# Filler matmuls on the tensor engine across the routing part of the expert stage and the start of the attention stage

A Trainium2 kernel in raw Bass, reviewed for correctness before it was run.

## The reference

~~~python
import numpy as np
import jax
import jax.numpy as jnp
def _softmax(x, axis=-1):
    return jax.nn.softmax(x, axis=axis)
def _gelu(x):
    return jax.nn.gelu(x, approximate=True)
def _silu(x):
    return jax.nn.silu(x)
def _sigmoid(x):
    return jax.nn.sigmoid(x)
def _layernorm(x, axis=-1, eps=1e-05):
    m = jnp.mean(x, axis=axis, keepdims=True)
    v = jnp.var(x, axis=axis, keepdims=True)
    return (x - m) / jnp.sqrt(v + eps)
def _scatter_add(tgt, idx, src, axis=0):
    return tgt.at[idx].add(src)
def _segment_sum(src, seg, n):
    return jax.ops.segment_sum(src, seg, n)
kernel_name = 'mk_macaron_d2_jaxref_r8_de271d'
def setup_inputs(seed: int=0):
    np.random.seed(seed)
    _w = jnp.asarray
    def _L0_attn_setup():
        import math
        import jax, jax.numpy as jnp
        import numpy as np
        B, S, D, H = (2, 256, 256, 16)
        HD = D // H
        ROPE_BASE = 10000.0
        def _rope_cos_sin(seqlen, dim):
            inv_freq = 1.0 / ROPE_BASE ** (jnp.arange(0, dim, 2, dtype=jnp.float32) / dim)
            t = jnp.arange(seqlen, dtype=jnp.float32)
            freqs = jnp.outer(t, inv_freq)
            return (jnp.cos(freqs), jnp.sin(freqs))
        key = jax.random.key(seed)
        k0, k1, k2 = jax.random.split(key, 3)
        return {'x': jax.random.normal(k0, (B, S, D), dtype=jnp.float32), 'Wqkv': jax.random.normal(k1, (D, 3 * D), dtype=jnp.float32) * 0.02, 'bqkv': jnp.zeros((3 * D,), dtype=jnp.float32), 'Wout': jax.random.normal(k2, (D, D), dtype=jnp.float32) * 0.02, 'bout': jnp.zeros((D,), dtype=jnp.float32)}
    _L0_attn_in = _L0_attn_setup()
    def _L0_ffn_setup():
        import jax, jax.numpy as jnp
        import numpy as np
        NUM_EXPERTS = 8
        TOP_K = 2
        key = jax.random.key(seed)
        ks = jax.random.split(key, 7)
        B, S, H, I, E = (4, 256, 256, 256, NUM_EXPERTS)
        sc = 0.02
        return {'hidden_states': jax.random.normal(ks[0], (B, S, H), dtype=jnp.float32), 'gate_w': jax.random.normal(ks[1], (E, H), dtype=jnp.float32) * sc, 'gate_b': jax.random.normal(ks[2], (E,), dtype=jnp.float32) * sc, 'w1': jax.random.normal(ks[3], (E, 2 * I, H), dtype=jnp.float32) * sc, 'b1': jax.random.normal(ks[4], (E, 2 * I), dtype=jnp.float32) * sc, 'w2': jax.random.normal(ks[5], (E, H, I), dtype=jnp.float32) * sc, 'b2': jax.random.normal(ks[6], (E, H), dtype=jnp.float32) * sc}
    _L0_ffn_in = _L0_ffn_setup()
    def _L1_attn_setup():
        import math
        import jax, jax.numpy as jnp
        import numpy as np
        HID = 256
        H = 16
        HKV = 8
        D = HID // H
        F = D
        SEQ = 256
        BATCH = 2
        THETA = 10000.0
        def _rotate_half(x):
            x1, x2 = (x[..., :x.shape[-1] // 2], x[..., x.shape[-1] // 2:])
            return jnp.concatenate((-x2, x1), axis=-1)
        def _softmax_kernel(x, R):
            n = jnp.sqrt(jnp.sum(x * x, axis=-1, keepdims=True))
            x = x / jnp.maximum(n, 1e-06)
            p = jnp.einsum('...d,ed->...e', x, R)
            feats = jnp.concatenate([jnp.sin(p), jnp.cos(p)], axis=-1)
            return feats / math.sqrt(F)
        key = jax.random.key(seed)
        ks = jax.random.split(key, 10)
        s = lambda k, shape, scale=0.02: jax.random.normal(k, shape, dtype=jnp.float32) * scale
        return {'hidden_states': jax.random.normal(ks[0], (BATCH, SEQ, HID), dtype=jnp.float32), 'Wq': s(ks[1], (HID, HID)), 'bq': s(ks[2], (HID,)), 'Wk': s(ks[3], (HKV * D, HID)), 'bk': s(ks[4], (HKV * D,)), 'Wv': s(ks[5], (HKV * D, HID)), 'bv': s(ks[6], (HKV * D,)), 'Wo': s(ks[7], (HID, HID)), 'bo': s(ks[8], (HID,)), 'rand_matrix': jax.random.normal(ks[9], (F // 2, D), dtype=jnp.float32)}
    _L1_attn_in = _L1_attn_setup()
    def _L1_ffn_setup():
        import jax, jax.numpy as jnp
        import numpy as np
        B, S, D, H = (4, 256, 256, 1024)
        def fwht(x):
            orig_shape = x.shape
            n = orig_shape[-1]
            x = x.reshape(-1, n)
            h = 1
            while h < n:
                xb = x.reshape(-1, n // (2 * h), 2, h)
                a = xb[:, :, 0, :]
                b = xb[:, :, 1, :]
                x = jnp.stack([a + b, a - b], axis=2).reshape(-1, n)
                h *= 2
            scale = jnp.asarray(1.0 / np.sqrt(n), dtype=x.dtype)
            return (x * scale).reshape(orig_shape)
        key = jax.random.key(seed)
        kx, k1, k2, k3 = jax.random.split(key, 4)
        x = jax.random.normal(kx, (B, S, D), dtype=jnp.float32)
        W1 = jax.random.normal(k1, (H, D), dtype=jnp.float32) * (1.0 / np.sqrt(D))
        W2 = jax.random.normal(k2, (D, H), dtype=jnp.float32) * (1.0 / np.sqrt(H))
        W3 = jax.random.normal(k3, (H, D), dtype=jnp.float32) * (1.0 / np.sqrt(D))
        return {'x': x, 'W1': W1, 'W2': W2, 'W3': W3}
    _L1_ffn_in = _L1_ffn_setup()
    _d = {'L0_attn_x': _L0_attn_in['x'], 'L0_attn_Wqkv': _L0_attn_in['Wqkv'], 'L0_attn_bqkv': _L0_attn_in['bqkv'], 'L0_attn_Wout': _L0_attn_in['Wout'], 'L0_attn_bout': _L0_attn_in['bout'], 'L0_ffn_gate_w': _L0_ffn_in['gate_w'], 'L0_ffn_gate_b': _L0_ffn_in['gate_b'], 'L0_ffn_w1': _L0_ffn_in['w1'], 'L0_ffn_b1': _L0_ffn_in['b1'], 'L0_ffn_w2': _L0_ffn_in['w2'], 'L0_ffn_b2': _L0_ffn_in['b2'], 'L1_attn_Wq': _L1_attn_in['Wq'], 'L1_attn_bq': _L1_attn_in['bq'], 'L1_attn_Wk': _L1_attn_in['Wk'], 'L1_attn_bk': _L1_attn_in['bk'], 'L1_attn_Wv': _L1_attn_in['Wv'], 'L1_attn_bv': _L1_attn_in['bv'], 'L1_attn_Wo': _L1_attn_in['Wo'], 'L1_attn_bo': _L1_attn_in['bo'], 'L1_attn_rand_matrix': _L1_attn_in['rand_matrix'], 'L1_ffn_W1': _L1_ffn_in['W1'], 'L1_ffn_W2': _L1_ffn_in['W2'], 'L1_ffn_W3': _L1_ffn_in['W3']}
    _x0 = _d['L0_attn_x']
    _d['L0_attn_x'] = jax.random.normal(jax.random.fold_in(jax.random.key(seed), 1), (4, 512, 256), dtype=_x0.dtype)
    del _x0
    return _d
def reference(L0_attn_x, L0_attn_Wqkv, L0_attn_bqkv, L0_attn_Wout, L0_attn_bout, L0_ffn_gate_w, L0_ffn_gate_b, L0_ffn_w1, L0_ffn_b1, L0_ffn_w2, L0_ffn_b2, L1_attn_Wq, L1_attn_bq, L1_attn_Wk, L1_attn_bk, L1_attn_Wv, L1_attn_bv, L1_attn_Wo, L1_attn_bo, L1_attn_rand_matrix, L1_ffn_W1, L1_ffn_W2, L1_ffn_W3):
    def _L0_attn_ref(x, Wqkv, bqkv, Wout, bout):
        import math
        import jax, jax.numpy as jnp
        import numpy as np
        B, S, D, H = (2, 256, 256, 16)
        HD = D // H
        ROPE_BASE = 10000.0
        def _rope_cos_sin(seqlen, dim):
            inv_freq = 1.0 / ROPE_BASE ** (jnp.arange(0, dim, 2, dtype=jnp.float32) / dim)
            t = jnp.arange(seqlen, dtype=jnp.float32)
            freqs = jnp.outer(t, inv_freq)
            return (jnp.cos(freqs), jnp.sin(freqs))
        b, s, d = x.shape
        hd = d // H
        qkv = (x @ Wqkv + bqkv).reshape(b, s, 3, H, hd)
        q, k, v = (qkv[:, :, 0], qkv[:, :, 1], qkv[:, :, 2])
        cos, sin = _rope_cos_sin(s, hd)
        c = cos[:, None, :]
        si = sin[:, None, :]
        def rot(t):
            t1, t2 = jnp.split(t.astype(jnp.float32), 2, axis=-1)
            return jnp.concatenate([t1 * c - t2 * si, t1 * si + t2 * c], axis=-1).astype(x.dtype)
        q = rot(q)
        k = rot(k)
        scale = 1.0 / math.sqrt(hd)
        scores = jnp.einsum('bthd,bshd->bhts', q, k * scale)
        causal_mask = jnp.triu(jnp.full((s, s), -10000.0, dtype=scores.dtype), 1)
        attn = jax.nn.softmax(scores + causal_mask, axis=-1)
        ctx = jnp.einsum('bhts,bshd->bthd', attn, v).reshape(b, s, d)
        return ctx @ Wout + bout
    def _L0_ffn_ref(hidden_states, gate_w, gate_b, w1, b1, w2, b2):
        import jax, jax.numpy as jnp
        import numpy as np
        NUM_EXPERTS = 8
        TOP_K = 2
        B, S, H = hidden_states.shape
        x = hidden_states.reshape(-1, H)
        logits = x @ gate_w.T + gate_b
        top_vals, top_idx = jax.lax.top_k(logits, TOP_K)
        routing = jax.nn.softmax(top_vals.astype(jnp.float32), axis=-1).astype(x.dtype)
        out = jnp.zeros_like(x)
        E = w1.shape[0]
        for e in range(E):
            h = x @ w1[e].T + b1[e]
            x_glu = h[:, 0::2]
            x_lin = h[:, 1::2]
            y = x_glu * jax.nn.sigmoid(1.702 * x_glu) * (x_lin + 1.0)
            ye = y @ w2[e].T + b2[e]
            we = jnp.sum(routing * (top_idx == e), axis=-1)
            out = out + ye * we[:, None]
        return out.reshape(B, S, H)
    def _L1_attn_ref(hidden_states, Wq, bq, Wk, bk, Wv, bv, Wo, bo, rand_matrix):
        import math
        import jax, jax.numpy as jnp
        import numpy as np
        HID = 256
        H = 16
        HKV = 8
        D = HID // H
        F = D
        SEQ = 256
        BATCH = 2
        THETA = 10000.0
        def _rotate_half(x):
            x1, x2 = (x[..., :x.shape[-1] // 2], x[..., x.shape[-1] // 2:])
            return jnp.concatenate((-x2, x1), axis=-1)
        def _softmax_kernel(x, R):
            n = jnp.sqrt(jnp.sum(x * x, axis=-1, keepdims=True))
            x = x / jnp.maximum(n, 1e-06)
            p = jnp.einsum('...d,ed->...e', x, R)
            feats = jnp.concatenate([jnp.sin(p), jnp.cos(p)], axis=-1)
            return feats / math.sqrt(F)
        b, s, _ = hidden_states.shape
        q = (hidden_states @ Wq.T + bq).reshape(b, s, H, D).transpose(0, 2, 1, 3)
        k = (hidden_states @ Wk.T + bk).reshape(b, s, HKV, D).transpose(0, 2, 1, 3)
        v = (hidden_states @ Wv.T + bv).reshape(b, s, HKV, D).transpose(0, 2, 1, 3)
        inv_freq = 1.0 / THETA ** (jnp.arange(0, D, 2, dtype=jnp.float32) / D)
        freqs = jnp.arange(s, dtype=jnp.float32)[:, None] * inv_freq[None, :]
        emb = jnp.concatenate((freqs, freqs), axis=-1)
        cos = jnp.cos(emb)[None, None, :, :]
        sin = jnp.sin(emb)[None, None, :, :]
        q = q * cos + _rotate_half(q) * sin
        k = k * cos + _rotate_half(k) * sin
        rep = H // HKV
        k = jnp.repeat(k, rep, axis=1)
        v = jnp.repeat(v, rep, axis=1)
        qp = _softmax_kernel(q, rand_matrix)
        kp = _softmax_kernel(k, rand_matrix)
        kv = jnp.einsum('bhsf,bhsd->bsfd', kp, v)
        out = jnp.einsum('bhsf,bsfd->bhsd', qp, kv)
        out = out.reshape(b, s, HID)
        return out @ Wo.T + bo
    def _L1_ffn_ref(x, W1, W2, W3):
        import jax, jax.numpy as jnp
        import numpy as np
        B, S, D, H = (4, 256, 256, 1024)
        def fwht(x):
            orig_shape = x.shape
            n = orig_shape[-1]
            x = x.reshape(-1, n)
            h = 1
            while h < n:
                xb = x.reshape(-1, n // (2 * h), 2, h)
                a = xb[:, :, 0, :]
                b = xb[:, :, 1, :]
                x = jnp.stack([a + b, a - b], axis=2).reshape(-1, n)
                h *= 2
            scale = jnp.asarray(1.0 / np.sqrt(n), dtype=x.dtype)
            return (x * scale).reshape(orig_shape)
        up_gate = jnp.einsum('bsd,hd->bsh', x, W1)
        up_lin = jnp.einsum('bsd,hd->bsh', x, W3)
        hidden = jax.nn.silu(up_gate) * up_lin
        hidden = fwht(hidden)
        out = jnp.einsum('bsh,dh->bsd', hidden, W2)
        return out
    x = L0_attn_x
    x = x + 0.5 * _L0_ffn_ref(_layernorm(x, axis=-1), L0_ffn_gate_w, L0_ffn_gate_b, L0_ffn_w1, L0_ffn_b1, L0_ffn_w2, L0_ffn_b2)
    x = x + _L0_attn_ref(_layernorm(x, axis=-1), L0_attn_Wqkv, L0_attn_bqkv, L0_attn_Wout, L0_attn_bout)
    x = x + 0.5 * _L0_ffn_ref(_layernorm(x, axis=-1), L0_ffn_gate_w, L0_ffn_gate_b, L0_ffn_w1, L0_ffn_b1, L0_ffn_w2, L0_ffn_b2)
    x = x + 0.5 * _L1_ffn_ref(_layernorm(x, axis=-1), L1_ffn_W1, L1_ffn_W2, L1_ffn_W3)
    x = x + _L1_attn_ref(_layernorm(x, axis=-1), L1_attn_Wq, L1_attn_bq, L1_attn_Wk, L1_attn_bk, L1_attn_Wv, L1_attn_bv, L1_attn_Wo, L1_attn_bo, L1_attn_rand_matrix)
    x = x + 0.5 * _L1_ffn_ref(_layernorm(x, axis=-1), L1_ffn_W1, L1_ffn_W2, L1_ffn_W3)
    return x
_drawn_inputs = setup_inputs
def setup_inputs(seed=0):
    import zlib
    import numpy as np
    out = dict(_drawn_inputs(seed))
    spreads = {'L0_attn_bqkv': (0.0, 0.1), 'L0_attn_bout': (0.0, 0.1)}
    factors = {'L0_attn_Wqkv': 4.117,
     'L0_ffn_gate_b': 7.598,
     'L0_ffn_b1': 8.0,
     'L0_ffn_b2': 3.501,
     'L1_attn_bq': 8.0,
     'L1_attn_bk': 8.0,
     'L1_attn_bv': 8.0,
     'L1_attn_bo': 3.24}
    for name, (base, spread) in spreads.items():
        noise = np.random.default_rng([zlib.crc32(name.encode()), seed]).standard_normal(out[name].shape)
        drawn = base * np.exp(spread * noise) if base else spread * noise
        out[name] = jnp.asarray(drawn.astype(out[name].dtype))
    for name, factor in factors.items():
        out[name] = (out[name] * factor).astype(out[name].dtype)
    return out
~~~

## The kernel before

This version passed the check below.

Parts that the change does not touch are left out, as marked.

~~~python
from contextlib import ExitStack
import numpy as np
import concourse.bass as bass
from concourse import mybir
ALU = mybir.AluOpType
ACT = mybir.ActivationFunctionType
F32 = mybir.dt.float32
F32R = mybir.dt.float32r
U32 = mybir.dt.uint32
I32 = mybir.dt.int32
AX_X = mybir.AxisListType.X
P = 128
BATCH, SEQ, D = 4, 512, 256
TOKENS = BATCH * SEQ
TILES = TOKENS // P
BATCH_P = P // BATCH
BT = SEQ // P
KC = D // P
EPS = 1e-5
E, I = 8, 256
IC = I // P
HID = 1024
HC = HID // P
H, HD = 16, 16
HALF = HD // 2
HKV = 8
MASK = -10000.0
SK = 64
NB = 2 * -(-((2 * TOKENS + E * (P - 1)) // P) // 2)
PAIRS = NB // 2
REAL = 2 * TOKENS
LO_ROW = 32
ROUND_P = 1.5 * 2.0 ** 23 * P
REC_W1 = KC * 2 * I
REC_W2 = IC * D
REC = REC_W1 + REC_W2 + 2 * IC
# ... lines 37 to 40 left out
class Semaphores:
# ... lines 42 to 44 left out
    def __call__(self, name):
        self.held.append(self.nc.alloc_semaphore(name=f"{self.tag}_{name}"))
# ... lines 47 to 50 left out
class Norm:
    def __init__(self, nc, sem, g, tag, slots):
# ... lines 53 to 60 left out
        self.hi_done = s("hi_done")
        self.lo_done = s("lo_done")
    def slot(self, b):
        return b % self.slots if isinstance(b, int) else 0
# ... lines 65 to 91 left out
    def turn(self, pe, b, banks):
        nc, g, q = self.nc, self.g, self.slot(b)
        pe.wait_ge(self.xn_done, b + 1)
        if not isinstance(b, int) or b >= self.slots:
            pe.wait_ge(self.lo_done, b - self.slots + 1)
        for k in range(KC):
            for i in range(BT):
# ... lines 99 to 105 left out
    def low(self, dve, b, banks, xt_hi, xt_lo):
        dve.wait_ge(self.hi_done, b + 1)
        self.nc.vector.tensor_tensor(xt_lo, self.g.ps[:, banks:banks + KC, :], f32(xt_hi),
                                     ALU.subtract).then_inc(self.lo_done, 1)
def program(nc, ins, out):
    with ExitStack() as ctx:
        sb = lambda n, shape, dt=F32: ctx.enter_context(nc.sbuf_tensor(n, shape, dt))
        sem = lambda n: ctx.enter_context(nc.semaphore(n))
        g = Shared()
        g.ps = ctx.enter_context(nc.psum_tensor("ps", [P, 8, 512], F32))
        g.x = sb("x", [P, TILES, D])
        g.turned_dram = [nc.dram_tensor(f"x_turned{n}", (TOKENS, D), F32, kind="Internal").ap() for n in range(2)]
# ... lines 118 to 123 left out
        g.rstd = sb("rstd", [P, BATCH, BT])
        g.ones = sb("ones", [P, P], F32R)
        g.strict = sb("strict", [P, P], F32R)
        g.column = sb("column", [P, P])
# ... lines 128 to 135 left out
        g.xn_dram = nc.dram_tensor("xn_rows", (TOKENS, D), F32, kind="Internal").ap()
        g.made_dram = nc.dram_tensor("made_rows", (REAL + NB * P, D), F32, kind="Internal").ap()
        x_dram = ins["x"].rearrange("b (t p) d -> p (b t) d", p=P)
        g.route = sb("route", [P, 2, TILES])
        g.back = nc.alloc_sbuf_tensor_at("back", [P, BATCH, 2, BT, D], F32, offset=nc.sbuf_base + 2 * 3 * D * 4)
        g.back_here = [sem(f"back_here{b}") for b in range(BATCH)]
        upper = lambda c, n, shape: [c.enter_context(nc.sbuf_tensor(f"{n}{q}", shape, F32R, side="right"))
                                     for q in range(2)]
        with ExitStack() as first:
            g.wqkv = upper(first, "wqkv", [P, KC, 3 * D])
            g.wout = upper(first, "wout", [P, KC, D])
            experts_stage(nc, g, ins, 0, x_dram)
            attention_stage(nc, g, ins)
        g.w1 = upper(ctx, "w1_", [P, KC, HID])
        one = KC * HID * 4
        ahead = lambda n, q, shape: nc.alloc_sbuf_tensor_at(f"{n}{q % 2}", shape, F32R, offset=nc.sbuf_top - (q + 1) * one)
        g.w3 = [ahead("w3_", q, [P, KC, HID]) for q in (0, 1)]
        g.w2 = [ahead("w2_", q, [P, HC, D]) for q in (2, 3)]
        experts_stage(nc, g, ins, 1, None)
        ctx.enter_context(nc.sbuf_tensor("w_space", [P, one], F32, side="right"))
        g.lqkv = upper(ctx, "lqkv", [P, KC, 2 * D])
        g.lout = upper(ctx, "lout", [P, KC, D])
        f = Shared()
        f.xn = sb("xn", [P, 2, BT, D])
        f.xt = [sb(f"xt{q}", [P, 2, KC, SEQ], F32R) for q in range(2)]
        f.bias = sb("bias", [P, 3])
        f.v_bias = sb("v_bias", [1, HKV * HD])
        f.one = sb("one", [1, P])
        f.bout = sb("lbout", [P, D])
        f.rope = [sb(f"rope{q}", [P, TILES, HD]) for q in range(2)]
        f.rope_wide = sb("rope_wide", [P, 2, BT, P // HD, HD])
        f.table = sb("table", [P, 2, 2, SEQ])
        f.between = sb("between", [P, 2, P // HD])
        f.head_ones = sb("head_ones", [P, P // HD])
        f.rand_blocks = sb("rand_blocks", [P, 2, P // HD * HALF])
        f.norm = Norm(nc, sem, g, "fea_norm", 2)
        f.next_norm = Norm(nc, sem, g, "had1_norm", 2)
        f.widened, f.tables_ps, f.tables_done = sem("widened"), sem("tables_ps"), sem("tables_done")
        hadamard_stage(nc, g, ins, 0, out, None, f)
        features_stage(nc, g, ins, f)
        hadamard_stage(nc, g, ins, 1, out, sem("stored"), f)
def by_tiles(rows, b):
    return rows.rearrange("(t p) d -> p t d", p=P)[:, b * BT:(b + 1) * BT, :]
def by_sixteens(rows):
    return rows.rearrange("(p a) d -> p a d", a=TILES)
def by_heads(rows, b):
    return rows[b * SEQ:(b + 1) * SEQ, :].rearrange("(h q) d -> q h d", h=TILES)
def load_back(sp, g, b):
    for r in range(2):
        sp.dma_start(g.back[:, b, r, :, :], by_tiles(g.made_dram[r * TOKENS:(r + 1) * TOKENS, :], b)) \
            .then_inc(g.back_here[b], 16)
def x_of(g):
    return lambda b: (lambda i: g.x[:, b * BT + i, :])
class Region:
    def __init__(self, nc, ctx, name, size):
        self.nc, self.name = nc, name
        self.base = self.at = nc.sbuf_base
        self.end = self.base + size
        ctx.enter_context(nc.sbuf_tensor(name, [P, size // 4], F32))
    def __call__(self, name, shape, dt=F32):
        tensor = self.nc.alloc_sbuf_tensor_at(f"{self.name}_{name}", shape, dt, offset=self.at)
        self.at += -(-4 * int(np.prod(shape[1:])) // 32) * 32
        assert self.at <= self.end, (self.name, name, self.at - self.end)
        return tensor
    def again(self):
        self.at = self.base
def constants(nc, pool, g, done):
    nc.gpsimd.memset(g.neg_half[:, :], -0.5)
    nc.gpsimd.memset(g.eps[:, :], EPS)
    nc.gpsimd.memset(f32(g.ones[:, :]), 1.0)
    exact = dict(allow_small_or_imprecise_dtypes=True)
    nc.gpsimd.iota(g.column[:, :], [[1, P]], base=0, channel_multiplier=0, **exact)
    nc.gpsimd.iota(g.blocks[:, :], [[P, NB]], base=0, channel_multiplier=0, **exact)
    nc.gpsimd.iota(g.token[:, :], [[TOKENS, 2], [P, TILES]], base=1, channel_multiplier=1, **exact)
    nc.gpsimd.iota(g.spare[:, :], [[P, NB]], base=REAL + 1, channel_multiplier=1, **exact)
    nc.gpsimd.iota(g.row[:, :], [[0, 1]], base=0, channel_multiplier=1, **exact)
    nc.gpsimd.iota(g.stand_in[:, :], [[0, NB]], base=1, channel_multiplier=1, **exact)
    nc.gpsimd.iota(g.ahead[:, :], [[1, P]], base=0, channel_multiplier=-1, **exact).then_inc(done, 1)
    pool.wait_ge(done, 1)
    nc.gpsimd.tensor_scalar(g.strict[:, :], g.ahead[:, :], 0.0, None, ALU.is_gt)
    nc.gpsimd.tensor_scalar(g.minus_low[:, :], g.row[:, :], float(LO_ROW), -1.0, ALU.is_ge, ALU.mult).then_inc(done, 1)
    pool.wait_ge(done, 2)
    nc.gpsimd.tensor_scalar(g.row_e[:, :], g.minus_low[:, :], float(LO_ROW), None, ALU.mult).then_inc(done, 1)
    pool.wait_ge(done, 3)
    nc.gpsimd.tensor_tensor(g.row_e[:, :], g.row_e[:, :], g.row[:, :], ALU.add).then_inc(done, 1)
def experts_stage(nc, g, ins, which, x_dram):
    with ExitStack() as ctx:
        tag = f"moe{which}"
        sb = lambda n, shape, dt=F32: ctx.enter_context(nc.sbuf_tensor(f"{tag}_{n}", shape, dt))
        sem = Semaphores(nc, ctx, tag)
        w = [sb(f"w{q}", [P, E, REC_W1 + REC_W2], F32R) for q in range(2)]
# ... lines 227 to 239 left out
        chosen = sb("chosen", [P, TILES, E], F32R)
        count = sb("count", [P, 4, E])
        pos = sb("pos", [P, 3, 2 * TILES])
        index = sb("index", [P, 2, NB], U32)
# ... lines 244 to 289 left out
        b1_here, b1_filled = sem("b1_here"), sem("b1_filled")
        pool_const, hi_split, lo_split, zeroed = sem("pool_const"), sem("hi_split"), sem("lo_split"), sem("zeroed")
        gate_split, logits_ready, logits_added = sem("gate_split"), sem("logits_ready"), sem("logits_added")
        gates_ps, gates_out, both_done = sem("gates_ps"), sem("gates_out"), sem("both_done")
        top_done, at_done = sem("top_done"), sem("at_done")
        routed, margin_done, route_done, chosen_done = (
            sem("routed"), sem("margin_done"), sem("route_done"), sem("chosen_done"))
        ranked, spread, tokens_ps, index_done, owner_done = (
            sem("ranked"), sem("spread"), sem("tokens_ps"), sem("index_done"), sem("owner_done"))
        b1_turned, b_hi, b_row = sem("b1_turned"), sem("b_hi"), sem("b_row")
        xn_stored = sem("xn_stored")
        gathered = [sem(f"gathered{s}") for s in range(2)]
        scattered = [sem(f"scattered{s}") for s in range(2)]
        x_turned, xhi_done, xlo_done, h_ready = sem("x_turned"), sem("xhi_done"), sem("xlo_done"), sem("h_ready")
        sig_done, gate_done, y_done, y_turned = sem("sig_done"), sem("gate_done"), sem("y_done"), sem("y_turned")
        yhi_done, ylo_done, o_ready, out_done = sem("yhi_done"), sem("ylo_done"), sem("o_ready"), sem("out_done")
        back_here = [sem(f"back_here{s}") for s in range(2)]
        combined = sem("combined")
        norm = Norm(nc, sem, g, "norm", BATCH)
        split = lambda t, name: [(t[0][:, k, :], t[1][:, k, :], ins[name][:, k, :]) for k in range(KC)]
        flat = lambda ap: ap.rearrange("p a n -> p (a n)")
        if which == 0:
            jobs = split(g.wqkv, "wqkv") + split(g.wout, "wout")
        else:
            jobs = [(flat(had_r[:, :, :]), later[:, 0:2 * P], flat(ins["had"]))]
# ... lines 315 to 323 left out
        Y_BANK, O_BANK = g.ps[:, 6, :], g.ps[:, 7, :]
# ... lines 325 to 327 left out
        def _(sp):
# ... lines 329 to 347 left out
            for b in range(BATCH):
                sp.wait_ge(norm.xn_done, b + 1)
                sp.dma_start(by_tiles(g.xn_dram[:, :], b), g.xn[:, b, :, :]).then_inc(xn_stored, 16)
                record(E // 2 + b)
            sp.wait_ge(owner_done, 1)
            for j, (hi, _, source) in enumerate(jobs):
                if j:
# ... lines 355 to 363 left out
            for b in range(BATCH if which == 1 else 0):
                if b >= 2:
                    sp.wait_ge(combined, 2 * (b - 1) + 1)
                for r in range(2):
                    sp.dma_start(back[:, b % 2, r, :, :], by_tiles(g.made_dram[r * TOKENS:(r + 1) * TOKENS, :], b)) \
                        .then_inc(back_here[b % 2], 16)
        @block.gpsimd
        def _(pool):
# ... lines 372 to 382 left out
            pool.wait_ge(xn_stored, 16 * BATCH)
            pool.wait_ge(index_done, 1)
            at = lambda q, n: bass.IndirectOffsetOnAxis(ap=index[:, q, n:n + 1], axis=0)
            def gather(j):
                if j >= 2:
                    pool.wait_ge(x_turned, j - 1)
                for i in range(2):
                    nc.gpsimd.indirect_dma_start(out=xs[:, j % 2, i, :], out_offset=None, in_=g.xn_dram[:, :],
                                                 in_offset=at(0, 2 * j + i)).then_inc(gathered[j % 2], 16)
            def scatter(j):
                pool.wait_ge(out_done, j + 1)
# ... lines 394 to 405 left out
        def _(pe):
# ... lines 407 to 409 left out
            def gates(b):
                pe.wait_ge(norm.lo_done, b + 1)
                if b >= 2:
                    pe.wait_ge(gates_out, b - 1)
                bank = g.ps[:, 2 + b % 2, :]
                nc.tensor.matmul(bank[0:2 * E, :], gate_r[:, 0, :, :].rearrange("p a e -> p (a e)"),
                                 xt[0][:, b % 2, 0, :], start=True, stop=False, skip_group_check=True)
                for k in range(KC):
                    nc.tensor.matmul(bank[0:E, :], gate_r[:, k, 0, :], xt[1][:, b % 2, k, :],
                                     start=False, stop=False, skip_group_check=True)
                nc.tensor.matmul(bank[0:2 * E, :], gate_r[:, 1, :, :].rearrange("p a e -> p (a e)"),
                                 xt[0][:, b % 2, 1, :], start=False, stop=True, skip_group_check=True) \
                    .then_inc(gates_ps, 1)
            def logits_of(b):
                pe.wait_ge(gates_out, b + 1)
                if b >= 2:
                    pe.wait_ge(logits_added, b - 1)
                for i in range(BT):
                    last = nc.tensor.matmul(g.ps[:, b % 2, i * E:(i + 1) * E], across[:, b % 2, i * P:(i + 1) * P],
                                            both[:, :], start=True, stop=True)
                last.then_inc(logits_ready, 1)
            norm.turn(pe, 0, 4)
            norm.turn(pe, 1, 6)
            gates(0)
            norm.turn(pe, 2, 4)
            gates(1)
            pe.wait_ge(both_done, 1)
            logits_of(0)
            norm.turn(pe, 3, 6)
            gates(2)
            logits_of(1)
            gates(3)
            logits_of(2)
            pe.wait_ge(b1_filled, 1)
            for q in range(2 * IC):
                last = nc.tensor.transpose(Y_BANK[:, q * P:(q + 1) * P], b1_src[:, q, :], g.ident[:, :])
            last.then_inc(b1_turned, 1)
            logits_of(3)
            pe.wait_ge(chosen_done, 1)
            by_expert = chosen[:, :, :].rearrange("p t e -> p e t")
            nc.tensor.matmul(g.ps[:, 2, 0:TILES * E], g.ones[:, :], by_expert, start=True, stop=True)
            nc.tensor.matmul(g.ps[:, 3, 0:TILES * E], g.strict[:, :], by_expert, start=True, stop=True) \
                .then_inc(ranked, 1)
            for r in range(2):
                pe.wait_ge(spread, r + 1)
                for n in range(r * TILES, (r + 1) * TILES):
                    last = nc.tensor.matmul(g.ps[:, 1, 0:NB], slot_row[:, n, :], slot_token[:, n, :],
                                            start=(n == 0), stop=(n == 2 * TILES - 1))
            last.then_inc(tokens_ps, 1)
            pe.wait_ge(lo_split, E)
            pe.wait_ge(b_row, 2)
            pe.wait_ge(owner_done, 1)
            def expert(n):
                return nc.tensor.value_load(owner_i[0:1, n:n + 1], min_val=0, max_val=E - 1)
            def turn(j):
                pe.wait_ge(gathered[j % 2], 32 * (j // 2 + 1))
                for i in range(2):
                    for k in range(KC):
                        last = nc.tensor.transpose(x_bank(j)[:, (i * KC + k) * P:(i * KC + k + 1) * P],
                                                   xs[:, j % 2, i, k * P:(k + 1) * P], g.ident[:, :])
                last.then_inc(x_turned, 1)
            def first(j):
                mine = [expert(2 * j + i) for i in range(2)]
                pe.wait_ge(xlo_done, j + 1)
                if j >= 2:
                    pe.wait_ge(y_done, j - 1)
                for i in range(2):
                    n = 2 * j + i
                    nc.tensor.matmul(h_bank(j, i), owner_row[:, n:n + 1].to_broadcast([P, P]), b1_row[:, :],
                                     start=True, stop=False)
                    for k in range(KC):
                        weight = lambda q: w[q][:, bass.ds(mine[i], 1), k * 2 * I:(k + 1) * 2 * I]
                        for a, c in ((0, 0), (1, 0), (0, 1)):
                            last = nc.tensor.matmul(h_bank(j, i), xb[a][:, j % 2, i, k, :], weight(c),
                                                    start=False, stop=(k == KC - 1 and c == 1))
                last.then_inc(h_ready, 1)
            def turn_y(j):
                pe.wait_ge(y_done, j + 1)
                if j:
                    pe.wait_ge(ylo_done, j)
                for i in range(2):
                    for c in range(IC):
                        last = nc.tensor.transpose(Y_BANK[:, (i * IC + c) * P:(i * IC + c + 1) * P],
                                                   y[:, j % 2, i, c, :], g.ident[:, :])
                last.then_inc(y_turned, 1)
            def second(j):
                mine = [expert(2 * j + i) for i in range(2)]
                pe.wait_ge(ylo_done, j + 1)
                if j:
                    pe.wait_ge(out_done, j)
                for i in range(2):
                    n = 2 * j + i
                    nc.tensor.matmul(O_BANK[:, i * D:(i + 1) * D], owner_row[:, n:n + 1].to_broadcast([P, P]),
                                     b2_row[:, :], start=(i == 0), stop=False, skip_group_check=True)
                    for c in range(IC):
                        weight = lambda q: w[q][:, bass.ds(mine[i], 1), REC_W1 + c * D:REC_W1 + (c + 1) * D]
                        for a, q in ((0, 0), (1, 0), (0, 1)):
                            last = nc.tensor.matmul(O_BANK[:, i * D:(i + 1) * D], yb[a][:, j % 2, i, c, :], weight(q),
                                                    start=False, stop=(c == IC - 1 and q == 1), skip_group_check=True)
                last.then_inc(o_ready, 1)
            turn(0)
# ... lines 511 to 519 left out
            if which == 1:
                pe.wait_ge(later_lo, len(jobs))
                pe.wait_ge(y_done, PAIRS)
                for o in range(HC):
                    for q in range(2):
                        for i in range(HC):
                            odd = bin(o & i).count("1") % 2
                            last = nc.tensor.matmul(g.ps[:, o // 2, (o % 2) * D:(o % 2 + 1) * D], had_r[:, odd, :],
                                                    part[q][:, i, :], start=(q == 0 and i == 0),
# ... lines 529 to 531 left out
        def _(act):
            def high(e):
                act.wait_ge(rec_here[e], 16)
                nc.scalar.activation(w[0][:, e, :], f32(w[1][:, e, :]), ACT.Copy).then_inc(hi_split, 1)
            def high_norm(b):
                if b >= 2:
# ... lines 538 to 609 left out
        def _(dve):
# ... lines 611 to 616 left out
            def low_weights(e):
                dve.wait_ge(hi_split, e + 1)
                nc.vector.tensor_tensor(w[1][:, e, :], f32(w[1][:, e, :]), f32(w[0][:, e, :]), ALU.subtract) \
                    .then_inc(lo_split, 1)
# ... lines 621 to 668 left out
            nc.vector.tensor_tensor(chosen[:, :, :], pick[:, 0, :, :], pick[:, 1, :, :], ALU.add) \
                .then_inc(chosen_done, 1)
            nc.vector.memset(count[:, 3, :], 1.0)
            dve.wait_ge(b_hi, 2)
            nc.vector.scalar_tensor_tensor(out=b1_row[:, :], in0=f32(b1_hi[:, :]), scalar=g.minus_low[:, :],
                                           in1=Y_BANK, op0=ALU.mult, op1=ALU.add).then_inc(b_row, 1)
            nc.vector.scalar_tensor_tensor(out=b2_row[:, :], in0=f32(b2_hi[:, :]), scalar=g.minus_low[:, :],
                                           in1=b2_src[:, :], op0=ALU.mult, op1=ALU.add).then_inc(b_row, 1)
            padded, ends, starts = count[:, 0, :], count[:, 1, :], count[:, 2, :]
            flat_of = lambda t: t[:, :, :].rearrange("p e t -> p (e t)")
            in_tile = g.ps[:, 2, 0:TILES * E]
            dve.wait_ge(ranked, 1)
            nc.vector.tensor_tensor_scan(flat_of(total), f32(g.ones[:, 0:TILES * E]), in_tile, 0.0,
                                         ALU.mult, ALU.add).then_inc(routed, 1)
            nc.vector.tensor_reduce(padded, in_tile.rearrange("p (e t) -> p e t", e=E), AX_X, ALU.add) \
# ... lines 684 to 692 left out
            dve.wait_ge(routed, 7)
            nc.vector.tensor_tensor_scan(ends, count[:, 3, :], padded, 0.0, ALU.mult, ALU.add).then_inc(routed, 1)
            dve.wait_ge(routed, 9)
            nc.vector.tensor_tensor(starts, ends, padded, ALU.subtract).then_inc(routed, 1)
# ... lines 697 to 744 left out
            dve.wait_ge(routed, 20)
            nc.vector.tensor_copy(index[:, :, :], index_f[:, 4:6, :]).then_inc(index_done, 1)
            nc.vector.tensor_tensor(past[:, :, :], g.blocks[:, :].unsqueeze(2).to_broadcast([P, NB, E]),
                                    ends.unsqueeze(1).to_broadcast([P, NB, E]), ALU.is_ge).then_inc(routed, 1)
# ... lines 749 to 754 left out
            nc.vector.tensor_scalar(owner_row[:, :], owner[:, :], g.row_e[:, :], None, ALU.is_equal) \
                .then_inc(owner_done, 1)
            for e in range(4, E):
                low_weights(e)
# ... lines 759 to 800 left out
            for b in range(BATCH if which == 1 else 0):
                if b == 2:
                    dve.wait_ge(w2_hi, 1)
                    nc.vector.scalar_tensor_tensor(
                        out=flat(g.w2[1][:, :, :]), in0=flat(g.ps[:, 0:4, :]), scalar=HID ** -0.5,
                        in1=f32(flat(g.w2[0][:, :, :])), op0=ALU.mult, op1=ALU.subtract)
                dve.wait_ge(back_here[b % 2], 32 * (b // 2 + 1))
                if b == 0:
                    dve.wait_ge(combined, 1)
# ... lines 810 to 818 left out
def attention_stage(nc, g, ins):
    with ExitStack() as ctx:
        sb = lambda n, shape, dt=F32: ctx.enter_context(nc.sbuf_tensor(f"att_{n}", shape, dt))
# ... lines 822 to 851 left out
        qk_ps, qk_out, v_ps, v_out = sem("qk_ps"), sem("qk_out"), sem("v_ps"), sem("v_out")
        a_done, b_done, rot_done, hi_done, lo_done = (
            sem("a_done"), sem("b_done"), sem("rot_done"), sem("hi_done"), sem("lo_done"))
        q1_ps, q1_out, k_ps, k_out, q2_ps, q2_out = (
            sem("q1_ps"), sem("q1_out"), sem("k_ps"), sem("k_out"), sem("q2_ps"), sem("q2_out"))
# ... lines 857 to 863 left out
        STEPS = 3
        WIDTH = (H // 2) * STEPS
        ALL = BATCH * WIDTH
        LAG = 7
        SCORES = ((0, 1), (2,), (3,))
        SHIFTED = ((0,), (1,), (2, 3))
        PAIR = H // 2
# ... lines 871 to 873 left out
        def _(sp):
# ... lines 875 to 883 left out
            for b in range(2, BATCH):
                sp.wait_ge(g.back_here[b - 2], 32)
                load_back(sp, g, b)
            for b in range(BATCH):
# ... lines 888 to 894 left out
        CONSTS = 16 * 6
        @block.gpsimd
        def _(pool):
# ... lines 898 to 922 left out
            def low(n):
# ... lines 924 to 926 left out
                for s, (stack, hi, lo) in enumerate(((q_stack, 0, 1), (k_stack, 0, 2))):
                    last = nc.gpsimd.tensor_tensor(stack[:, b % 2, i, :, lo * HD:(lo + 1) * HD], halves[:, s, :, :],
                                                   f32(stack[:, b % 2, i, :, hi * HD:(hi + 1) * HD]), ALU.subtract)
                last.then_inc(lo_done, 1)
            def keep_causal(t):
                w, step = t // STEPS, t % STEPS
# ... lines 933 to 969 left out
        def _(pe):
# ... lines 971 to 976 left out
            def project(b, i, bank, cols, done):
                out = g.ps[:, bank, 0:cols.stop - cols.start]
                nc.tensor.matmul(out, g.ones[:, :], b_row[:, cols], start=True, stop=False)
                steps = [(k, a, c) for k in range(KC) for a, c in ((0, 0), (0, 1), (1, 0))]
                for q, (k, a, c) in enumerate(steps):
                    last = nc.tensor.matmul(out, xt[a][:, k, i * P:(i + 1) * P], g.wqkv[c][:, k, cols],
                                            start=False, stop=(q == len(steps) - 1))
                last.then_inc(done, 1)
# ... lines 985 to 997 left out
            def turn_q1(w):
                pe.wait_ge(lo_done, 4 * (w // PAIR) + 4)
                if w >= 3:
                    pe.wait_ge(q2_out, w - 2)
# ... lines 1002 to 1009 left out
            def scores(t):
# ... lines 1011 to 1014 left out
                for a in range(2):
# ... lines 1016 to 1018 left out
                    for i in SCORES[step]:
                        n = (i + 1) * P
                        last = nc.tensor.matmul(g.ps[:, a, col:col + n], q1[at, w % 2, i * P:n], kt[at, w % 4, 0:n],
                                                start=True, stop=True)
                        col += n
                    last.then_inc(s_ps, 1)
            def shifted(t):
# ... lines 1026 to 1028 left out
                for a in range(2):
# ... lines 1030 to 1032 left out
                    for j in SHIFTED[step]:
                        n = SEQ - j * P
                        last = nc.tensor.matmul(g.ps[:, 2 + a, col:col + n], kt[at, w % 4, j * P:(j + 1) * P],
                                                q2[at, w % 2, j * P:SEQ], start=True, stop=True)
                        col += n
                    last.then_inc(st_ps, 1)
            def weigh(group, j):
                b = group // 4
                if j == BT - 1:
                    pe.wait_ge(causal, 2 * STEPS * (group + 1))
                    pe.wait_ge(v_out, 4 * b + 4)
                    pe.wait_ge(sum_out, group)
                    pe.wait_ge(cleared, 1)
                for c in range(4):
                    w, a = 2 * group + c // 2, c % 2
                    h = 4 * (group % 4) + c
                    last = nc.tensor.matmul(g.ps[32 * c:32 * c + HD + 1, 7, j * P:SEQ], v[:, b % 2, j, h, :],
                                            probs[:, w % 3, a, part(j):part(j) + SEQ - j * P],
                                            start=(j == BT - 1), stop=(j == 0), skip_group_check=True)
                if j == 0:
                    last.then_inc(pv_done, 1)
            def turn_sums(b, i, bank):
                if i == 0:
                    pe.wait_ge(sum_out, 4 * b + 4)
                for q in range(4):
                    last = nc.tensor.transpose(g.ps[:, bank, q * P:(q + 1) * P], summed[:, q, i * P:(i + 1) * P],
                                               g.ident[:, :])
                last.then_inc(sum_turned, 1)
            def turn_context(b, k, bank):
                pe.wait_ge(context_done, 4 * b + 4)
                for i in range(BT):
                    last = nc.tensor.transpose(g.ps[:, bank, i * P:(i + 1) * P], context[:, i, k * P:(k + 1) * P],
                                               g.ident[:, :])
                last.then_inc(ct_ps, 1)
            def project_half(b, half, bank):
                pe.wait_ge(clo_done, 2 * b + 2)
                steps = [(k, a, c) for k in range(KC) for a, c in ((0, 0), (0, 1), (1, 0))]
                for i in range(2):
                    t = 2 * half + i
                    for q, (k, a, c) in enumerate(steps):
                        last = nc.tensor.matmul(g.ps[:, bank, i * D:(i + 1) * D], ct[a][:, k, t * P:(t + 1) * P],
                                                g.wout[c][:, k, :], start=(q == 0), stop=(q == len(steps) - 1))
                last.then_inc(out_ps, 1)
            turn_x(0, 0, 0)
            turn_x(0, 1, 1)
            pe.wait_ge(b_row_done, 1)
            for i in range(BT):
                if i >= 2:
                    pe.wait_ge(qk_out, i - 1)
                    pe.wait_ge(v_out, i - 1)
                project_qk(0, i, 2 + i % 2)
                project_v(0, i, 5 + i % 2)
            turn_q1(0)
            turn_k(0)
            for t in range(ALL + LAG + 5):
                b, u = t // WIDTH, t % WIDTH
                s, step = t // STEPS, t % STEPS
                if t == 0:
                    pe.wait_ge(xlo_done, 2)
                if t == LAG:
                    pe.wait_ge(qk_out, 4)
                if t < ALL:
                    scores(t)
                if LAG <= t < ALL + LAG:
                    shifted(t - LAG)
                if 14 <= t and (t - 14) // 6 < 4 * BATCH:
                    if (t - 14) % 6 == 0:
                        weigh((t - 14) // 6, 3)
                        weigh((t - 14) // 6, 2)
                    elif (t - 14) % 6 == 1:
                        weigh((t - 14) // 6, 1)
                        weigh((t - 14) // 6, 0)
                if step == 0 and s + 1 < BATCH * PAIR:
                    turn_q1(s + 1)
                elif step == 1 and s + 1 < BATCH * PAIR:
                    turn_k(s + 1)
                elif step == 2 and 1 <= s <= BATCH * PAIR:
                    turn_q2(s - 1)
                front, tail = b + 1, b - 1
                if front < BATCH:
                    if u == 0:
                        pe.wait_ge(v_out, 4 * b + 4 if b == 0 else 4 * b + 3)
                        if b >= 2:
                            pe.wait_ge(x_added, 2 * (b - 2) + 1)
                        turn_x(front, 0, 5)
                    elif u == 1:
                        pe.wait_ge(v_out, 4 * b + 4)
                        if b >= 2:
                            pe.wait_ge(x_added, 2 * (b - 2) + 2)
                        turn_x(front, 1, 6)
                    elif u == 3:
                        project_qk(front, 0, 6)
# ... lines 1125 to 1305 left out
        def _(dve):
# ... lines 1307 to 1319 left out
            def rope_a(n):
                dve.wait_ge(qk_out, n + 1)
                if n >= 2:
                    dve.wait_ge(lo_done, n - 1)
                heads = lambda t: t[:, n % 2, :].rearrange("p (h d) -> p h d", d=HD)
                nc.vector.tensor_tensor(heads(rot), heads(qk),
# ... lines 1326 to 1370 left out
            def add_back(b, half):
                if half == 0:
                    dve.wait_ge(g.back_here[b], 32)
                for r in range(2):
                    if r:
# ... lines 1376 to 1482 left out
def hadamard_stage(nc, g, ins, which, out, stored, f):
    with ExitStack() as ctx:
        tag = f"had{which}"
        sb = lambda n, shape, dt=F32: ctx.enter_context(nc.sbuf_tensor(f"{tag}_{n}", shape, dt))
# ... lines 1487 to 1501 left out
        BLOCKS = P // HD
        UNITS = HC * BATCH
# ... lines 1504 to 1508 left out
        def _(sp):
            if which == 0:
# ... lines 1511 to 1514 left out
                sp.dma_start(f.bias[:, :], ins["lbias"][0:3 * P].rearrange("(c p) -> p c", p=P),
                             allow_slow_non_contiguous=True).then_inc(bias_here, 16)
                sp.dma_start(f.v_bias[:, :], ins["lbias"][3 * P:2 * D].rearrange("(a n) -> a n", a=1)) \
                    .then_inc(bias_here, 16)
# ... lines 1519 to 1539 left out
        def _(pool):
# ... lines 1541 to 1543 left out
            if which == 0:
# ... lines 1545 to 1547 left out
                nc.gpsimd.iota(f.between[:, 0, :], [[HD, BLOCKS]], base=0, channel_multiplier=-1,
                               allow_small_or_imprecise_dtypes=True).then_inc(ones_done, 1)
                pool.wait_ge(ones_done, 1)
                nc.gpsimd.tensor_scalar(f.between[:, 1, :], f.between[:, 0, :], 0.0, None, ALU.is_le)
# ... lines 1552 to 1565 left out
        def _(pe):
# ... lines 1567 to 1570 left out
            def first(n):
# ... lines 1572 to 1574 left out
                if c == 0:
                    pe.wait_ge(norm.lo_done, b + 1)
                for half, w in enumerate((g.w1, g.w3)):
                    for k in range(KC):
# ... lines 1579 to 1583 left out
            def second(n):
                b, c = n // HC, n % HC
                pe.wait_ge(ylo_done, n + 1)
                for i in range(BT):
                    o = g.ps[:, pair(b) + i // 2, (i % 2) * D:(i % 2 + 1) * D]
                    at = slice(i * P, (i + 1) * P)
                    for q, (a, w) in enumerate(((yhi, 0), (yhi, 1), (ylo, 0))):
                        last = nc.tensor.matmul(o, a[:, n % 4, at], g.w2[w][:, c, :],
                                                start=(c == 0 and q == 0 and i % 2 == 0),
                                                stop=(c == HC - 1 and q == 2), skip_group_check=True)
                last.then_inc(second_done, 1)
            def turn_ahead():
                pe.wait_ge(x_added, BATCH - 1)
                f.norm.turn(pe, 0, pair(BATCH))
            def turn_tables():
                pe.wait_ge(f.widened, 1)
                pe.wait_ge(f.norm.lo_done, 1)
                for q in range(2):
                    for i in range(BT):
# ... lines 1603 to 1716 left out
def features_stage(nc, g, ins, f):
    QK = 3
    QKH = H + HKV
    ANG = P // HD * HALF
    N2 = QK * ANG
    V0 = 256
    GROUPS = BATCH
    LEAD = 8
    RING = (0, 1, 7)
    TWO_PI = 2.0 * np.pi
    ROUND = 1.5 * 2.0 ** 23
    with ExitStack() as ctx:
        sb = lambda n, shape, dt=F32: ctx.enter_context(nc.sbuf_tensor(f"fea_{n}", shape, dt))
# ... lines 1730 to 1761 left out
        STEPS = range(-LEAD, TILES + 3)
# ... lines 1763 to 1805 left out
        def _(pe):
# ... lines 1807 to 1818 left out
            def project(gr, c):
                pe.wait_ge(norm.lo_done, gr + 1)
                steps = [(k, a, b) for k in range(KC) for a, b in ((0, 0), (0, 1), (1, 0))]
                for q, (k, a, b) in enumerate(steps):
# ... lines 1823 to 1825 left out
            def tile(t):
# ... lines 1827 to 1833 left out
                for q, (k, a, b) in enumerate(steps):
                    nc.tensor.matmul(out, xt[a][:, gr % 2, k, at], g.lqkv[b][:, k, QK * P:2 * D],
                                     start=(q == 0), stop=False)
                nc.tensor.matmul(out, one[:, :], v_bias[:, :], start=False, stop=True)
                pe.wait_ge(roped, QK * (gr + 1))
                for c in range(QK):
# ... lines 1840 to 2070 left out
def _laid_out(a):
# ... lines 2072 to 2083 left out
    sixteens = lambda r: c(np.tile(r.reshape(1, BATCH_P, TILES, HD), (BATCH, 1, 1, 1)).reshape(P, TILES, HD)
# ... lines 2085 to 2102 left out
def kernel(**inputs):
# ... lines 2104 to 2110 left out
    for name, a in laid.items():
        arrays[f"in_{name}"] = _np.ascontiguousarray(a)
        ins[name] = nc.dram_tensor(f"in_{name}", a.shape, _mybir.dt.from_np(a.dtype), kind="ExternalInput").ap()
    out = nc.dram_tensor("out_x", (BATCH, SEQ, D), F32, kind="ExternalOutput").ap()
# ... lines 2115 to 2118 left out
~~~

## The change

The tensor engine idles while the vector engine ranks tokens and builds gather indices, and again while attention waits for its first expert rows and rotated heads. A helper, `spin`, issues throwaway matmuls of `g.ones` against weights already in SBUF, writing PSUM banks not then in use. Each burst but the first is released by a semaphore that marks progress through the idle stretch, so the array's clock should still be at full rate when the real matmuls start. No result of a filler matmul is read.

~~~diff
--- before.py
+++ after.py
@@ -183,8 +183,11 @@
 def load_back(sp, g, b):
     for r in range(2):
         sp.dma_start(g.back[:, b, r, :, :], by_tiles(g.made_dram[r * TOKENS:(r + 1) * TOKENS, :], b)) \
             .then_inc(g.back_here[b], 16)
+def spin(nc, g, bank, moving, count):
+    for _ in range(count):
+        nc.tensor.matmul(g.ps[:, bank, :], g.ones[:, :], moving, start=True, stop=True)
 def x_of(g):
     return lambda b: (lambda i: g.x[:, b * BT + i, :])
 class Region:
     def __init__(self, nc, ctx, name, size):
@@ -449,14 +452,25 @@
             by_expert = chosen[:, :, :].rearrange("p t e -> p e t")
             nc.tensor.matmul(g.ps[:, 2, 0:TILES * E], g.ones[:, :], by_expert, start=True, stop=True)
             nc.tensor.matmul(g.ps[:, 3, 0:TILES * E], g.strict[:, :], by_expert, start=True, stop=True) \
                 .then_inc(ranked, 1)
+            streamed = w[0][:, 0, 0:SEQ]
+            pe.wait_ge(hi_split, 1)
+            spin(nc, g, 4, streamed, 8)
+            pe.wait_ge(routed, 16)
+            spin(nc, g, 4, streamed, 8)
             for r in range(2):
                 pe.wait_ge(spread, r + 1)
                 for n in range(r * TILES, (r + 1) * TILES):
                     last = nc.tensor.matmul(g.ps[:, 1, 0:NB], slot_row[:, n, :], slot_token[:, n, :],
                                             start=(n == 0), stop=(n == 2 * TILES - 1))
             last.then_inc(tokens_ps, 1)
+            pe.wait_ge(index_done, 1)
+            spin(nc, g, 4, streamed, 6)
+            pe.wait_ge(owner_done, 1)
+            spin(nc, g, 4, streamed, 8)
+            pe.wait_ge(gathered[0], 16)
+            spin(nc, g, 4, streamed, 4)
             pe.wait_ge(lo_split, E)
             pe.wait_ge(b_row, 2)
             pe.wait_ge(owner_done, 1)
             def expert(n):
@@ -1072,8 +1086,11 @@
                     for q, (k, a, c) in enumerate(steps):
                         last = nc.tensor.matmul(g.ps[:, bank, i * D:(i + 1) * D], ct[a][:, k, t * P:(t + 1) * P],
                                                 g.wout[c][:, k, :], start=(q == 0), stop=(q == len(steps) - 1))
                 last.then_inc(out_ps, 1)
+            streamed = g.wqkv[0][:, 0, 0:SEQ]
+            pe.wait_ge(g.back_here[0], 32)
+            spin(nc, g, 0, streamed, 16)
             turn_x(0, 0, 0)
             turn_x(0, 1, 1)
             pe.wait_ge(b_row_done, 1)
             for i in range(BT):
@@ -1081,8 +1098,11 @@
                     pe.wait_ge(qk_out, i - 1)
                     pe.wait_ge(v_out, i - 1)
                 project_qk(0, i, 2 + i % 2)
                 project_v(0, i, 5 + i % 2)
+            for i in (2, 3):
+                pe.wait_ge(lo_done, i)
+                spin(nc, g, 0, streamed, 6)
             turn_q1(0)
             turn_k(0)
             for t in range(ALL + LAG + 5):
                 b, u = t // WIDTH, t % WIDTH
~~~

## The check

The check is the build for the chip, then a run in the instruction-level simulator with its race detector on. The run must end, and the outputs must be finite and agree with the reference within bounds. The ways it can end:

A. it passes
B. a data race: two accesses to the same memory (SBUF, PSUM or DRAM) that nothing orders, a PSUM bank conflict among them
C. a semaphore race: a wait that different increments can meet, or an increment or clear that is not ordered with a wait and can change what the wait sees
D. deadlock or hang: instructions wait on each other for ever, whether the build finds the cycle, the simulator stops, or the run times out
E. NaN or inf turns up in an output or on the way
F. wrong values: finite, but they differ from the reference by more than the check allows
G. a read of memory that was never written or still holds another tile's data, or an access out of bounds
H. the build refuses the kernel: no space, an operand or instruction that the hardware rules do not allow, or a check of the builder such as low-precision accumulation
I. the chip stops the program with an error

## The review, before the run

**Operands of `spin`.** `g.ones` is `[P, P]` F32R and the moving slice is `[P, 512]` F32R. The output is one full bank of 512 fp32 columns with `start=True, stop=True`. The shape and dtype are legal, and no accumulation group is open in bank 4 or bank 0 at those points.

**Expert stage, bank 4.** Earlier writers are `norm.turn(pe, 0, 4)` and `norm.turn(pe, 2, 4)`. Their readers finish before `lo_done` reaches 3, because `low` waits on `hi_done` first. `gates(3)` has already waited for `lo_done` 4. Gates use banks 2 and 3, logits banks 0 and 1, ranks banks 2 and 3, tokens bank 1, and the bias transposes bank 6. Later expert matmuls follow on the same engine. Safe.

**Reading `w[0][:, 0, 0:SEQ]`.** `high(e)` writes it and increments `hi_split`; `low_weights(e)` waits for `e + 1`, so the first increment belongs to expert 0. Low weights go to `w[1]`. Safe.

**`routed` 16.** This would deadlock if the sixteenth increment came after the vector engine's wait for `tokens_ps`. The visible waits place `ends` at 9 and `starts` at 10. Adding starts, selecting, reducing and splitting `pos` into block and row plausibly reach 16. Four more make up the index work before `wait_ge(routed, 20)`. The lines are hidden, so some doubt stays.

**`index_done` and `owner_done`.** Each follows `tokens_ps`, which the tensor engine has already signalled. The old code also waited for `owner_done`. No cycle.

**`gathered[0]` 16.** This is the place that deserves the least trust. `gather(0)` issues two indirect DMAs, i = 0 and i = 1, each with `.then_inc(gathered[j % 2], 16)` on the same semaphore. Nothing waits between them.

The old consumer waits `32 * (j // 2 + 1)`, the sum of both. The new `pe.wait_ge(gathered[0], 16)` asks for half of that sum. It can be met by the first gather, by the second, or by part of each. The Trainium skill's page on DMA says the 16 steps come from engines that finish independently. It adds that two DMAs in flight on one semaphore can fill each other's count, and that one queue does not order their completion.

No data depends on this wait: `spin` reads only weights, and `turn(0)` still waits for 32. So neither stale data nor a data race follows. The wait itself is still ambiguous, and a check on semaphores need not care what the waiter touches.

Elsewhere the visible kernel avoids such waits. `rec_here[e]` is one semaphore per record, `g.back_here[b]` is waited at 32 for two loads, and `xn_stored` is waited at `16 * BATCH`. That suggests the detector, or the author's own rule, forbids partial counts.

**Attention, first burst.** `pe.wait_ge(g.back_here[0], 32)` is the full sum of `load_back`'s two DMAs. Those loads need the scatters of the previous stage, not any tensor work of this one. `g.wqkv[0]` was finished in that stage. Bank 0 has no live reader before `turn_x(0, 0, 0)`. Safe.

**Attention, second burst.** `lo_done` is incremented once per `low(n)`, in order, on one engine; waits for 2 and 3 are below the 4 that `turn_q1(0)` needs. All four projections are issued before, so rope can progress.

Bank 0 was read for `xt` high and low. The projections read both halves, and `lo_done` 2 lies downstream of them, so those reads are over. `scores(0)` comes later on the same engine. Safe.

**Numerics and space.** No buffer is added and no filler result is consumed.

A 27%, B 5%, C 58%, D 6%, E 0.5%, F 1%, G 1%, H 1%, I 0.5%.

Forecast: C

## The result

The version failed with a semaphore race.

~~~text
SemaphoreRace: PE (I-608) waits for semaphore $146 moe0_gathered0 >= 16, which can be met by Pool (I-170) (incremented it to 16) and also by Pool (I-173) (incremented it to 32): on hardware the wait may pass after either.
~~~

## The repair

A later version passed the same check. Against the failing version:

~~~diff
--- before.py
+++ after.py
@@ -462,19 +462,19 @@
                 pe.wait_ge(spread, r + 1)
                 for n in range(r * TILES, (r + 1) * TILES):
                     last = nc.tensor.matmul(g.ps[:, 1, 0:NB], slot_row[:, n, :], slot_token[:, n, :],
                                             start=(n == 0), stop=(n == 2 * TILES - 1))
             last.then_inc(tokens_ps, 1)
             pe.wait_ge(index_done, 1)
             spin(nc, g, 4, streamed, 6)
             pe.wait_ge(owner_done, 1)
             spin(nc, g, 4, streamed, 8)
-            pe.wait_ge(gathered[0], 16)
+            pe.wait_ge(lo_split, E - 2)
             spin(nc, g, 4, streamed, 4)
             pe.wait_ge(lo_split, E)
             pe.wait_ge(b_row, 2)
             pe.wait_ge(owner_done, 1)
             def expert(n):
                 return nc.tensor.value_load(owner_i[0:1, n:n + 1], min_val=0, max_val=E - 1)
             def turn(j):
                 pe.wait_ge(gathered[j % 2], 32 * (j // 2 + 1))
                 for i in range(2):
~~~

## Why

**The fault.** The change adds one wait in the expert stage that asks for half of what its semaphore receives in one step:

`pe.wait_ge(gathered[0], 16)`

The increments come from `gather(j)` on the Pool engine. Each trip runs `for i in range(2)` and issues an `indirect_dma_start` with `.then_inc(gathered[j % 2], 16)`. For j = 0, the transfer for i = 0 takes `gathered[0]` from 0 to 16 and the transfer for i = 1 takes it from 16 to 32 in issue order. No wait stands between the two.

The next trip on this semaphore is j = 2, and it first waits for `x_turned` to reach 1. That increment comes from `turn(0)`, which stands after the new wait in tensor-engine order. So only the two transfers of `gather(0)` can meet the wait.

The message says exactly this. The tensor engine's wait for 16 on `moe0_gathered0` can be met by I-170, "incremented it to 16", and by I-173, "incremented it to 32". By those values, I-170 is the i = 0 gather and I-173 the i = 1 gather.

Completion order between the two is not fixed, so the count 16 does not say which gather has landed, or that either has. The older wait in `turn(j)` does not have this trouble. It asks for `32 * (j // 2 + 1)`, the sum of all transfers on that semaphore up to and including trip j, which is reached only when both transfers of that trip are complete.

**The repair.** One line changes. The wait becomes `pe.wait_ge(lo_split, E - 2)`, which is 6.

In the lines shown, `lo_split` is raised only in `low_weights(e)`, by 1, by instructions of the vector engine. The last calls stand in `for e in range(4, E):`, directly after the `owner_done` increment. If each record is split once in order, the sixth increment belongs to e = 5. One compute instruction brings the count to 6, so the wait has one meaning.

It cannot add a deadlock, because the next lines already wait for `lo_split` to reach `E`.

This is a cure and not a way to quiet the check: the ambiguous wait is gone, and the data wait for 32 in `turn(j)` is untouched. The last burst is now paced by the weight split instead of by the arrival of gathered rows.

Waiting for 32 on `gathered[0]` would also remove the ambiguity (not run). The burst would then run only once the rows needed by `turn(0)` were already there; how much idle time would be left before `lo_split` reaches `E` is not shown.

**Lines without a part in it.** `spin` itself, bank 4, the waits on `hi_split`, `routed`, `index_done` and `owner_done`, and the bursts in the attention stage are the same in the failing and the passing version.

**Not settled.** The message shown names one fault. The second call of `experts_stage` has the same line and would be expected to fail alike (not run). Nothing shown says what either version gains in time. The calls of `low_weights` for the first four records are left out.

## On a chip

No wrong result would be expected: the burst behind this wait reads only `g.ones`, which earlier matmuls use too, and `w[0]`, already guarded by `pe.wait_ge(hi_split, 1)`, and its output is never used, so an early pass would only start four filler matmuls sooner. That rests on the code; the ambiguity itself is real on the chip, since the Trainium skill's page "DMA: Bandwidth & Descriptors" says that two DMAs in flight on one semaphore can fill each other's count, which would be harmful if the waiter read the gathered rows. No chip run is shown.

## The review in hindsight

The review was right, and the step that decided it was counting the increments of one trip: "`gather(0)` issues two indirect DMAs, i = 0 and i = 1, each with `.then_inc(gathered[j % 2], 16)` on the same semaphore." Set against the old wait for 32, that shows the new 16 to be half a step.

It also kept two questions apart: whether any data depends on the wait (none does) and whether the wait has one meaning (it has not). This ruled out wrong values and a data race without clearing the line.

Its doubt about `routed` 16 concerned lines that are left out, and the passing version, which keeps that wait, closes it. The 27% left on a pass fits a doubt whether the check objects to a wait that guards no data; the message settles that it does.

## What to carry to other kernels

When a wait is added on a semaphore that DMAs raise, count every unordered increment that can be in flight at that moment and make the threshold the full sum of these and of all earlier ones. A threshold of 16 on a semaphore that two unordered transfers share can be met by either of them, or on a chip by part of each. The race check objects even where the waiter reads none of the transferred data, so a wait used only for pacing needs the same care. For pacing, an intermediate value of a semaphore raised by one compute engine in its own program order was accepted here; check that nothing else raises that semaphore.
